# A change to a kernel

A Trainium2 kernel in raw Bass. Each change is traced through the code before it is run; then its result is given, and at the end why.

## The inputs

From the reference program:

~~~python
kernel_name = 'mk_gnn_resnorm_d4_gnn_r8_476dd4'
~~~

The reference program's inputs, by name, type and shape:

~~~text
x: float32 [12500, 32]
src: int32 [400000]
dst: int32 [400000]
edge_attr_2: float32 [400000, 2]
edge_attr_32: float32 [400000, 32]
edge_type_4: int32 [400000]
L0_gnn_W1: float32 [32, 64]
L0_gnn_b1: float32 [64]
L0_gnn_W2: float32 [64, 32]
L0_gnn_b2: float32 [32]
L0_gnn_Wg: float32 [32, 32]
L0_gnn_bg: float32 [32]
L1_gnn_weight: float32 [9, 32, 32]
L1_gnn_root_w: float32 [32, 32]
L1_gnn_root_b: float32 [32]
L2_gnn_w1_W: float32 [32, 32]
L2_gnn_w1_b: float32 [32]
L2_gnn_w2_W: float32 [32, 32]
L2_gnn_w2_b: float32 [32]
L2_gnn_a: float32 [1, 32]
L3_gnn_W1: float32 [96, 64]
L3_gnn_b1: float32 [64]
L3_gnn_W2: float32 [64, 32]
L3_gnn_b2: float32 [32]
~~~

## The kernel

This version passes the check below. Parts that the changes do not touch are left out, as marked.

~~~python
from contextlib import ExitStack
import concourse.bass as bass
from concourse import mybir
F32 = mybir.dt.float32
I32 = mybir.dt.int32
BF16 = mybir.dt.bfloat16
ALU = mybir.AluOpType
ACT = mybir.ActivationFunctionType
AX = mybir.AxisListType
N, E, D, H = 12500, 400000, 32, 64
P = 128
EPP = E // P
NP, NJ = 125, 100
T = 25
SLOTS = 5
LOOPS = EPP // (T * SLOTS)
T1 = 5
# ... lines 18 to 25 stand in the diff
def repeat(eng, count):
    def build(body):
        body(0)
        with eng.Fori(1, count) as i:
            body(i)
    return build
def wait(eng, sem, value):
    if not isinstance(value, int) or value > 0:
        eng.wait_ge(sem, value)
class Chain:
    def __init__(self, eng, sem):
        self.eng, self.sem, self.n, self.base = eng, sem, 0, None
# ... lines 38 to 44 left out
        self.n, self.per = 0, per_iteration
# ... lines 46 to 49 left out
class Pools:
    live = []
    def __init__(self, nc, stack, tag):
        self.nc, self.stack, self.tag = nc, stack, tag
    def sb(self, name, shape, dt=F32):
        return self.stack.enter_context(self.nc.sbuf_tensor(f"{self.tag}_{name}", shape, dt))
    def ps(self, name, shape):
        return self.stack.enter_context(self.nc.psum_tensor(f"{self.tag}_{name}", shape, F32))
    def sem(self, name):
        self.live.append(self.nc.alloc_semaphore(name=f"{self.tag}_{name}"))
        return self.live[-1]
    def sems(self, name, n=SLOTS):
        return [self.sem(f"{name}{k}") for k in range(n)]
# ... lines 63 to 66 left out
def by_partition(ap, parts=P):
    return ap.rearrange("(p t) f -> p t f", p=parts)
def spread(ap, shape):
    return ap.to_broadcast(shape)
def stage_indices(act, src, idx, idx_ready, gathered, tiles, loops):
    @repeat(act, loops)
    def _(i):
        for b in range(SLOTS):
            wait(act, gathered[b], i * (16 * tiles))
            act.activation(idx[:, b, :], src[:, bass.ds(i * (SLOTS * tiles) + b * tiles, tiles)],
                           ACT.Copy).then_inc(idx_ready[b], 1)
# ... lines 78 to 92 left out
def store_running(sp, running, run_rows, scanned, stored, loops):
    @repeat(sp, loops)
    def _(i):
        for b in range(SLOTS):
            wait(sp, scanned[b], i + 1)
            sp.dma_start(run_rows[:, bass.ds(i * (SLOTS * T) + b * T, T), :], running[:, b]).then_inc(stored[b], 16)
# ... lines 99 to 207 stand in the diff
        m = Pools(nc, stack, f"carry{g.phase}")
        g.phase += 1
        ps = m.ps("ps", [P, 4, 512])
        tail_t, state = m.sb("tail_t", [r, P]), m.sb("state", [r, P + 1])
        head = m.sb("head", [P, w])
        tail_max, max_t = m.sb("tail_max", [P, r]), m.sb("max_t", [r, P])
        max_state, drift = m.sb("max_state", [r, P + 1]), m.sb("drift", [r, 2, P])
# ... lines 215 to 222 stand in the diff
            def _(pe):
                if soft:
                    pe.wait_ge(prepared, 1)
                    pe.transpose(ps[0:r, 1, 0:P], tail_max[:, :], g.ident[:, :])
                pe.transpose(ps[0:r, 0, 0:P], tail[:, 0:r], g.ident[:, :]).then_inc(turned, 1)
# ... lines 228 to 230 left out
                pe.transpose(ps[:, 2, 0:r], state[:, 0:P], g.ident[0:r, 0:r]).then_inc(back, 1)
            @block.scalar
            def _(act):
                if soft:
                    act.wait_ge(exp_in, 1)
                    act.activation(drift[:, :, :], drift[:, :, :], ACT.Exp).then_inc(exp_out, 1)
                    act.wait_ge(exp_in, 2)
                    act.activation(fade[:, :], fade[:, :], ACT.Exp).then_inc(exp_out, 1)
            @block.vector
            def _(dve):
# ... lines 241 to 271 left out
                else:
# ... lines 273 to 278 left out
                    dve.scalar_tensor_tensor(head[:, 0:r], ps[:, 2, 0:r], fade[:, 1:2], head[:, 0:r],
                                             ALU.mult, ALU.add).then_inc(head_ok, 1)
            @block.gpsimd
            def _(pool):
                rows = run_dram[0:E + P, 0:w]
                pool.indirect_dma_start(head[:, :], None, rows, bass.IndirectOffsetOnAxis(
                    ap=g.head_idx[:, 0:1], axis=0)).then_inc(head_in, 16)
                pool.wait_ge(head_ok, 1)
# ... lines 287 to 296 stand in the diff
    chain(dve.tensor_scalar(scratch[:, :], scratch[:, :], MAGIC, None, ALU.add))
    chain(dve.tensor_scalar(scratch[:, :], scratch[:, :], -MAGIC, None, ALU.add))
    chain(dve.tensor_copy(high[:, :], scratch[:, :]))
    chain(dve.scalar_tensor_tensor(low[:, :], scratch[:, :], -float(NJ), ids, ALU.mult, ALU.add))
def mark(dve, hot, b, steps, high, low, at):
# ... lines 302 to 305 left out
def count(pe, counts, hot, b):
    for t in range(T):
        last = pe.matmul(counts, hot[:, b, 0:NP, t], hot[:, b, NP:NP + NJ, t], start=False, stop=False,
                         skip_group_check=True)
    return last
def prepare(nc, g, a):
    with ExitStack() as stack:
# ... lines 313 to 315 left out
        nothing = m.sb("nothing", [P, NP], BF16)
# ... lines 317 to 320 left out
        stage, turned, hid = m.sb("stage", [NP, GJ * D]), m.sb("turned", [P, NP]), m.sb("hid", [H + 1, GJ * NP])
        counts = m.ps("counts", [NP, 512])
        turn_ps, hid_ps, h0_ps, small_ps = (m.ps(n, [P, 512]) for n in ("turn_ps", "hid_ps", "h0_ps", "small_ps"))
# ... lines 324 to 456 left out
                def _(i):
                    for b in range(SLOTS):
                        k, n = b % 2, b // 2
                        wait(dve, used[k], i * (3 - k) + n if n else i * (3 - k))
                        mark(dve, hot, k, g.steps, g.high, g.low, i * (SLOTS * T) + b * T).then_inc(marked[k], 1)
# ... lines 462 to 466 left out
                dve.tensor_scalar(g.norm_src[:, :], counts[:, 0:NJ], 1.0, None, ALU.add).then_inc(s["root_in"], 1)
# ... lines 468 to 474 left out
        sent = m.sem("sent")
        with nc.Block() as block:
            @block.sync
            def _(sp):
                for dram, rows in pairs:
                    sp.dma_start(by_partition(dram, NP), rows).then_inc(sent, 16)
                sp.wait_ge(sent, 16 * len(pairs))
def gcn_edges(nc, g):
    with ExitStack() as stack:
        m = Pools(nc, stack, "gcn")
        idx = m.sb("idx", [P, SLOTS, T], I32)
        rows, running = m.sb("rows", [P, SLOTS, T, D]), m.sb("running", [P, SLOTS, T, D])
        hot, nothing = m.sb("hot", [P, 2, NP + NJ, T], BF16), m.sb("nothing", [P, NP], BF16)
# ... lines 488 to 490 left out
        prepared, counted, zeroed, link, ends_in = (m.sem(n) for n in ("prepared", "counted", "zeroed", "link", "ends_in"))
# ... lines 492 to 498 left out
        with nc.Block() as block:
            @block.scalar
            def _(act):
                stage_indices(act, g.src, idx, idx_ready, gathered, T, LOOPS)
            @block.gpsimd
            def _(pool):
                pool.memset(below[:, :], 1.0).then_inc(below_ok, 1)
                pool.wait_ge(below_ok, 1)
                pool.affine_select(out=below[:, :], in_=below[:, :], compare_op=ALU.is_gt, fill=0.0,
                                   base=0, pattern=[[1, NP]], channel_multiplier=-1).then_inc(below_ok, 1)
                gather_rows(pool, g.table[:, 0:D], rows, idx, idx_ready, scanned, gathered, T, LOOPS)
# ... lines 510 to 515 left out
                def _(i):
                    for b in range(SLOTS):
                        sp.dma_start(fill[:, bass.ds(i * (SLOTS * T * D) + b * T * D, T * D)],
                                     zero_slot[:, :]).then_inc(zeroed, 16)
                        wait(sp, scanned[b], i + 1)
                        sp.dma_start(run_rows[:, bass.ds(i * (SLOTS * T) + b * T, T), :],
                                     running[:, b]).then_inc(stored[b], 16)
# ... lines 523 to 530 left out
                def _(i):
                    for b in range(SLOTS):
                        k, n = b % 2, b // 2
                        wait(pe, marked[k], i * (3 - k) + n + 1)
                        count(pe, counts[:, 0:NJ], hot, k).then_inc(used[k], 1)
# ... lines 536 to 544 left out
            def _(dve):
# ... lines 546 to 607 left out
                chain(dve.tensor_scalar(work[:, :], work[:, :], float(E), None, ALU.add))
                chain(dve.tensor_tensor(cum[:, :], cum[:, :], g.deg[:, :], ALU.subtract))
                chain(dve.tensor_tensor(cum[:, :], cum[:, :], work[:, :], ALU.subtract))
                chain(dve.tensor_tensor(cum[:, :], cum[:, :], g.mask[:, :], ALU.mult))
# ... lines 612 to 657 stand in the diff
        idx = m.sb("idx", [P, SLOTS, T1], I32)
        rows = m.sb("rows", [P, SLOTS, T1, K1 * D])
# ... lines 660 to 662 left out
        place = m.sb("place", [P, EPP + T, 2])
        coef = m.sb("coef", [P, T, 2, 3])
        placed, link, scanned, stored, based, halved = (
            m.sem(n) for n in ("placed", "link", "scanned", "stored", "based", "halved"))
        idx_ready, gathered, slot_free = (m.sems(n) for n in ("idx_ready", "gathered", "slot_free"))
        with nc.Block() as block:
# ... lines 669 to 686 left out
            def _(pool):
                gather_rows(pool, g.spline_rows, rows, idx, idx_ready, slot_free, gathered, T1, LOOPS1)
# ... lines 689 to 694 left out
                def _(i):
                    wait(sp, scanned, i + 1)
                    sp.dma_start(run_rows[:, bass.ds(i * T, T), :], running[:, 0]).then_inc(stored, 16)
                sp.wait_ge(stored, 16 * LOOPS1)
            @block.vector
            def _(dve):
# ... lines 701 to 715 left out
                def _(i):
# ... lines 717 to 734 left out
                    for f in range(D):
                        last = dve.tensor_tensor_scan(
                            running[:, 0, :, f], g.keep[:, bass.ds(i * T, T)], msg[:, :, f],
                            running[:, 1, T - 1, f:f + 1], ALU.mult, ALU.add)
                    last.then_inc(scanned, 1)
                    wait(dve, scanned, i + 1)
                    chain(dve.tensor_copy(running[:, 1, T - 1, :], running[:, 0, T - 1, :]))
# ... lines 742 to 773 stand in the diff
        idx = m.sb("idx", [P, SLOTS, T], I32)
        rows, running = m.sb("rows", [P, SLOTS, T, D + 1]), m.sb("running", [P, SLOTS, T, D + 2])
        top, drift, weighted = m.sb("top", [P, T + 1]), m.sb("drift", [P, 2, T]), m.sb("weighted", [P, T, D + 1])
        score = m.sb("score", [P, T])
        idx_ready, gathered, scanned, stored = (m.sems(n) for n in ("idx_ready", "gathered", "scanned", "stored"))
        link, exp_in, exp_out = m.sem("link"), m.sem("exp_in"), m.sem("exp_out")
        with nc.Block() as block:
# ... lines 781 to 785 left out
                def _(i):
                    for b in range(SLOTS):
                        wait(act, gathered[b], (i + 1) * (16 * T))
                        stage_ahead(act, g, idx, idx_ready, T, i + 1, b)
                        wait(act, exp_in, i * SLOTS + b + 1)
                        act.activation(drift[:, :, :], drift[:, :, :], ACT.Exp).then_inc(exp_out, 1)
            @block.gpsimd
            def _(pool):
                gather_rows(pool, g.att_rows, rows, idx, idx_ready, scanned, gathered, T, LOOPS)
            @block.sync
            def _(sp):
                store_running(sp, running, by_partition(g.run[0:E, 0:D + 2]), scanned, stored, LOOPS)
                finish_stores(sp, stored, LOOPS)
            @block.vector
            def _(dve):
# ... lines 801 to 805 left out
                def _(i):
                    chain.loop(i, 8 * SLOTS)
                    for b in range(SLOTS):
                        at = i * (SLOTS * T) + b * T
                        before = (b - 1) % SLOTS
# ... lines 811 to 824 left out
                        wait(dve, scanned[before], i + 1 if b else i)
                        chain(dve.tensor_copy(running[:, b, :, D + 1], top[:, 1:T + 1]))
                        for f in range(D + 1):
                            last = dve.tensor_tensor_scan(
                                running[:, b, :, f], drift[:, 0, :], weighted[:, :, f],
                                running[:, before, T - 1, f:f + 1], ALU.mult, ALU.add)
                        last.then_inc(scanned[b], 1)
                        wait(dve, scanned[b], i + 1)
# ... lines 833 to 887 stand in the diff
    GROUPS = SLOTS * PER
    with ExitStack() as stack:
        m = Pools(nc, stack, "edge_mlp")
        idx = m.sb("idx", [P, SLOTS, T], I32)
        rows = m.sb("rows", [P, SLOTS, T, H])
# ... lines 893 to 899 left out
        (started, turned, turned_sb, product, summed, hid_turned, hid_turned_sb, valued, value_sb, first) = (
            m.sem(n) for n in ("started turned turned_sb product summed hid_turned hid_turned_sb valued value_sb "
                               "first").split())
        with nc.Block() as block:
            @block.sync
            def _(sp):
                places = by_partition(g.fill_rows[0:E, :])
                attrs = by_partition(a["edge_attr_32"])
                run_rows = by_partition(g.run[0:E, 0:D])
# ... lines 909 to 914 left out
                def _(i):
                    for b in range(SLOTS):
                        wait(sp, scanned[b], i + 1)
                        sp.dma_start(run_rows[:, bass.ds(i * (SLOTS * T) + b * T, T), :],
                                     running[:, b]).then_inc(stored[b], 16)
                        load(i, b, (i + 1) * (SLOTS * T) + b * T)
# ... lines 921 to 926 left out
            def _(pool):
                pool.indirect_dma_start(x_dst[:, SLOTS - 1, T - 1, :], None, g.table[:, 0:D],
                                        bass.IndirectOffsetOnAxis(ap=g.first_dst[:, 0:1], axis=0)).then_inc(first, 16)
                gather_rows(pool, g.mlp_rows, rows, idx, idx_ready, scanned, gathered, T, LOOPS)
# ... lines 931 to 1020 left out
            def _(dve):
# ... lines 1022 to 1025 left out
                def _(i):
# ... lines 1027 to 1045 left out
                    def maximum(b):
                        at, before = i * (SLOTS * T) + b * T, (b - 1) % SLOTS
# ... lines 1048 to 1050 left out
                        for f in range(D):
                            last = dve.tensor_tensor_scan(
                                running[:, b, :, f], g.pen[:, bass.ds(at, T)], value[:, b % 2, :, f],
                                running[:, before, T - 1, f:f + 1], ALU.add, ALU.max)
                        last.then_inc(scanned[b], 1)
                    spread_rows(0)
                    for s in range(GROUPS + 5):
                        if s % PER == 0 and s // PER + 1 < SLOTS:
                            spread_rows(s // PER + 1)
                        if 0 <= s - 1 < GROUPS:
                            add_source(s - 1)
                        if 0 <= s - 5 < GROUPS and (s - 5) % PER == PER - 1:
                            maximum((s - 5) // PER)
# ... lines 1064 to 1089 stand in the diff
    g = Globals()
    g.phase = 0
    Pools.live.clear()
    with ExitStack() as stack:
# ... lines 1094 to 1096 left out
        g.ident = m.sb("ident", [P, P])
        g.x = m.sb("x", [NP, NJ, D])
        g.rooted = m.sb("rooted", [NP, NJ, D])
        g.end_idx, g.start_idx, g.node_id = (m.sb(n, [NP, NJ], I32) for n in ("end_idx", "start_idx", "node_id"))
        g.mask, g.pen_node, g.deg = (m.sb(n, [NP, NJ]) for n in ("mask", "pen_node", "deg"))
        g.norm_src = m.sb("norm_src", [NP, NJ])
        g.stat = m.sb("stat", [NP, 2, NJ])
        g.head_idx, g.first_dst, g.iota_e = (m.sb(n, [P, 1], I32) for n in ("head_idx", "first_dst", "iota_e"))
        g.keep_row, g.pen_row = m.sb("keep_row", [D + 2, P]), m.sb("pen_row", [D + 2, P])
        g.tail = m.sb("tail", [P, D + 2])
        g.zeros = m.sb("zeros", [P, D + 2])
        g.score_w = m.sb("score_w", [P, D])
        g.bias = m.sb("bias", [P, 6, H])
        g.wg, g.w_s, g.w_a = (m.sb(n, [P, GJ, D]) for n in ("wg", "w_s", "w_a"))
        g.w_p, g.w_d, g.w_e = (m.sb(n, [P, GJ, H]) for n in ("w_p", "w_d", "w_e"))
        g.w_v = m.sb("w_v", [P, 2, D])
        g.w_y = m.sb("w_y", [P, GJ, (K1 + 1) * D])
        dram = lambda name, shape: nc.dram_tensor(name, shape, F32, kind="Internal").ap()
        g.table = dram("node_rows", (N, D))
        g.spline_rows = dram("spline_rows", (N, K1 * D))
        g.att_rows = dram("att_rows", (N, D + 1))
        g.mlp_rows = dram("mlp_rows", (N, H))
        g.fill_rows = dram("fill_rows", (E + N, D))
# ... lines 1120 to 1122 left out
            g.h0 = f.sb("h0", [NP, NJ, D])
# ... lines 1124 to 1152 left out
        sent = Pools(nc, stack, "spare").sem("sent")
        with nc.Block() as block:
            @block.sync
            def _(sp):
                sp.dma_start(g.run[E:E + P, :], g.zeros[:, 0:D]).then_inc(sent, 16)
                sp.wait_ge(sent, 16)
# ... lines 1159 to 1175 left out
~~~

## The check

Each version is built for the chip and then run in the instruction-level simulator with its race detector on. The run must end, and the outputs must be finite and agree with the reference within bounds. A version can fail by a data race, a semaphore race, a deadlock, NaN or inf, wrong values, a read of memory that it has not written, or a refusal by the build. The simulator fills memory that was never written with NaN and refuses most reads of bytes that still belong to an earlier tile.

## Change 1, to the kernel above

~~~diff
--- before.py
+++ after.py
@@ -18,8 +18,9 @@
 LOOPS1 = EPP // (T1 * SLOTS)
 K1 = 9
 GJ = 4
-UNROLL = 5
-NLOOPS = NJ // (GJ * UNROLL)
+CHUNKS = 5
+CJ = NJ // CHUNKS
+GROUPS = CJ // GJ
 BIG = 1e38
 MAGIC = 12582912.0
 EPS = 1e-5
@@ -99,109 +100,211 @@
 def finish_stores(sp, stored, loops):
     for b in range(SLOTS):
         sp.wait_ge(stored[b], 16 * loops)
-def layer_norm(dve, act, chain, x, tmp, stat, sem_var, sem_std):
-    wide = [NP, NJ, D]
-    chain(dve.tensor_reduce(stat[:, 0, :], x[:, :, :], AX.X, ALU.add))
-    chain(dve.tensor_scalar(stat[:, 0, :], stat[:, 0, :], 1.0 / D, None, ALU.mult))
-    chain(dve.tensor_tensor(x[:, :, :], x[:, :, :], spread(stat[:, 0, :, None], wide), ALU.subtract))
-    chain(dve.tensor_tensor(tmp[:, :, :], x[:, :, :], x[:, :, :], ALU.mult))
-    chain(dve.tensor_reduce(stat[:, 1, :], tmp[:, :, :], AX.X, ALU.add))
-    dve.tensor_scalar(stat[:, 1, :], stat[:, 1, :], 1.0 / D, EPS, ALU.mult, ALU.add).then_inc(sem_var, 1)
-    dve.wait_ge(sem_std, 1)
-    chain(dve.reciprocal(stat[:, 1, :], stat[:, 1, :]))
-    chain(dve.tensor_tensor(x[:, :, :], x[:, :, :], spread(stat[:, 1, :, None], wide), ALU.mult))
-def norm_root(act, stat, sem_var, sem_std):
-    act.wait_ge(sem_var, 1)
-    act.activation(stat[:, 1, :], stat[:, 1, :], ACT.Sqrt).then_inc(sem_std, 1)
-def node_linear(nc, tag, ident, terms, width, sink, table=None):
+def layer_norm(dve, chain, g, cols, tmp, var_ok, std_ok, n, done):
+    wide = [NP, CJ, D]
+    x, mean, var = g.x[:, cols, :], g.stat[:, 0, cols], g.stat[:, 1, cols]
+    chain(dve.tensor_reduce(mean, x, AX.X, ALU.add))
+    chain(dve.tensor_scalar(mean, mean, 1.0 / D, None, ALU.mult))
+    chain(dve.tensor_tensor(x, x, spread(g.stat[:, 0, cols, None], wide), ALU.subtract))
+    chain(dve.tensor_tensor(tmp[:, cols, 0:D], x, x, ALU.mult))
+    chain(dve.tensor_reduce(var, tmp[:, cols, 0:D], AX.X, ALU.add))
+    dve.tensor_scalar(var, var, 1.0 / D, EPS, ALU.mult, ALU.add).then_inc(var_ok, 1)
+    dve.wait_ge(std_ok, n + 1)
+    chain(dve.reciprocal(var, var))
+    dve.tensor_tensor(x, x, spread(g.stat[:, 1, cols, None], wide), ALU.mult).then_inc(done, 1)
+class Linear:
+    def __init__(self, terms, width):
+        self.terms, self.width, self.wide = terms, width, width * GJ > 512
+def node_phase(nc, g, tag, run_rows, rows, before, linear, take, after, finish=None, table=None, sends=(),
+               root_first=None, place=None):
     with ExitStack() as stack:
         m = Pools(nc, stack, tag)
-        nt = len(terms)
-        bank = 512
-        stage = m.sb("stage", [NP, 2, nt, GJ * D])
-        turned = m.sb("turned", [P, 2, nt, NP])
-        turn_ps = m.ps("turn_ps", [P, 2, bank])
-        out_w = bank if width > 128 else width
-        nslot = 1 if width > 128 else 2
-        out_all = m.ps("out_ps", [NP, nslot, GJ * out_w if width > 128 else bank])
-        out_ps = out_all[:, :, 0:GJ * out_w].rearrange("p s (q w) -> p s q w", q=GJ)
-        staged, turned_ps, turned_sb = m.sem("staged"), m.sem("turned_ps"), m.sem("turned_sb")
-        product, taken, sent = m.sem("product"), m.sem("taken"), m.sems("sent", 2)
-        chain_sem = m.sem("chain")
-        row_stage = m.sb("row_stage", [NP, 2, GJ, table[1]]) if table else None
-        sends = {0: 3, 1: 2}
+        fetched, row_sent = m.sems("fetched", CHUNKS), m.sems("row_sent", 2)
+        (link, made, var_ok, std_ok, normed, finished, staged, turned_ps, turned_sb, product, taken, taken_act,
+         sent, root_in, root, placed) = (m.sem(n) for n in (
+             "link made var_ok std_ok normed finished staged turned_ps turned_sb product taken taken_act "
+             "sent root_in root placed").split())
+        kinds = [k for k in (linear, table and table[0]) if k]
+        nt = max([len(k.terms) for k in kinds], default=1)
+        if kinds:
+            stage, turned = m.sb("stage", [NP, 2, nt, GJ * D]), m.sb("turned", [P, 2, nt, NP])
+            turn_ps, small_ps = m.ps("turn_ps", [P, 2, 512]), m.ps("small_ps", [NP, 2, 512])
+        if table:
+            row_stage = m.sb("row_stage", [NP, 2, GJ, table[1].shape[1]])
+        if table and table[0].wide:
+            wide_ps = m.ps("wide_ps", [NP, GJ, 512])
+        jobs = [(c, k, u) for c in range(CHUNKS) for k in kinds for u in range(GROUPS)]
+        def batch(c, kind):
+            return [n for n, (c_, k, _) in enumerate(jobs) if c_ == c and k is kind]
+        def cols_of(n):
+            c, _, u = jobs[n]
+            return slice(c * CJ + u * GJ, c * CJ + (u + 1) * GJ)
+        def before_of(n, wide):
+            return sum(1 for _, k, _ in jobs[:n] if k.wide == wide)
+        def result(n):
+            k = jobs[n][1]
+            if k.wide:
+                return wide_ps[:, :, 0:k.width]
+            return small_ps[:, before_of(n, False) % 2, 0:GJ * k.width].rearrange("p (q w) -> p q w", q=GJ)
+        def table_number(n):
+            return sum(1 for _, k, _ in jobs[:n] if table and k is table[0])
         with nc.Block() as block:
+            @block.gpsimd
+            def _(pool):
+                for c in range(CHUNKS):
+                    for j in range(c * CJ, (c + 1) * CJ):
+                        pool.indirect_dma_start(rows[:, j, :], None, run_rows, bass.IndirectOffsetOnAxis(
+                            ap=g.end_idx[:, j:j + 1], axis=0)).then_inc(fetched[c], 16)
+                if place is not None:
+                    for c in range(CHUNKS):
+                        pool.wait_ge(normed, c + 1)
+                        for j in range(c * CJ, (c + 1) * CJ):
+                            pool.indirect_dma_start(
+                                place, bass.IndirectOffsetOnAxis(ap=g.start_idx[:, j:j + 1], axis=0),
+                                g.x[:, j, :], None).then_inc(placed, 16)
+                    pool.wait_ge(placed, 16 * NJ)
             @block.scalar
             def _(act):
-                @repeat(act, NLOOPS)
-                def _(i):
-                    def put(b):
-                        if b >= 2:
-                            wait(act, turned_ps, i * UNROLL + b - 1)
-                        else:
-                            wait(act, turned_ps, i * UNROLL)
-                        for k, (rows, _) in enumerate(terms):
-                            last = act.activation(
-                                stage[:, b % 2, k, :].rearrange("p (j f) -> p j f", f=D),
-                                rows[:, bass.ds(i * (GJ * UNROLL) + b * GJ, GJ), :], ACT.Copy)
-                        last.then_inc(staged, 1)
-                    put(0)
-                    for b in range(UNROLL):
-                        if b + 1 < UNROLL:
-                            put(b + 1)
-                        wait(act, turned_ps, i * UNROLL + b + 1)
-                        wait(act, product, i * UNROLL + max(b - 1, 0))
-                        act.activation(
-                            turned[:, b % 2, :, :],
-                            turn_ps[:, b % 2, 0:nt * NP].rearrange("p (k n) -> p k n", n=NP),
-                            ACT.Copy).then_inc(turned_sb, 1)
+                if root_first:
+                    act.wait_ge(root_in, 1)
+                    act.activation(root_first, root_first, ACT.Sqrt).then_inc(root, 1)
+                def put(n):
+                    act.wait_ge(turned_ps, n - 1) if n > 1 else None
+                    for k, (tile, _) in enumerate(jobs[n][1].terms):
+                        last = act.activation(stage[:, n % 2, k, :].rearrange("p (j f) -> p j f", f=D),
+                                              tile[:, cols_of(n), :], ACT.Copy)
+                    last.then_inc(staged, 1)
+                def take_wide(n):
+                    act.wait_ge(product, n + 1)
+                    b = table_number(n)
+                    if b >= 2:
+                        act.wait_ge(row_sent[b % 2], 16 * (b // 2))
+                    act.activation(row_stage[:, b % 2, 2:4, :], wide_ps[:, 2:4, 0:K1 * D], ACT.Copy)
+                    at = cols_of(n).start
+                    act.activation(g.rooted[:, at + 2:at + 4, :], wide_ps[:, 2:4, K1 * D:K1 * D + D],
+                                   ACT.Copy).then_inc(taken_act, 1)
+                def turn_rows(c, kind):
+                    ns = batch(c, kind)
+                    put(ns[0])
+                    for n in ns:
+                        if n + 1 in ns:
+                            put(n + 1)
+                        act.wait_ge(turned_ps, n + 1)
+                        act.wait_ge(product, n - 1) if n > 1 else None
+                        k = len(kind.terms)
+                        act.activation(turned[:, n % 2, 0:k, :],
+                                       turn_ps[:, n % 2, 0:k * NP].rearrange("p (k n) -> p k n", n=NP),
+                                       ACT.Copy).then_inc(turned_sb, 1)
+                        if kind.wide and n > ns[0]:
+                            take_wide(n - 1)
+                    if kind.wide:
+                        take_wide(ns[-1])
+                for c in range(CHUNKS):
+                    if linear:
+                        act.wait_ge(made, c + 1)
+                        turn_rows(c, linear)
+                    act.wait_ge(var_ok, c + 1)
+                    cols = slice(c * CJ, (c + 1) * CJ)
+                    act.activation(g.stat[:, 1, cols], g.stat[:, 1, cols], ACT.Sqrt).then_inc(std_ok, 1)
+                    if table:
+                        act.wait_ge(normed, c + 1)
+                        turn_rows(c, table[0])
             @block.tensor
             def _(pe):
-                @repeat(pe, NLOOPS)
-                def _(i):
-                    def turn(b):
-                        wait(pe, staged, i * UNROLL + b + 1)
-                        wait(pe, turned_sb, i * UNROLL + max(b - 1, 0))
-                        for k in range(nt):
-                            last = pe.transpose(turn_ps[:, b % 2, k * NP:(k + 1) * NP], stage[:, b % 2, k, :],
-                                                ident[0:NP, 0:NP])
-                        last.then_inc(turned_ps, 1)
-                    turn(0)
-                    for b in range(UNROLL):
-                        if b + 1 < UNROLL:
-                            turn(b + 1)
-                        wait(pe, turned_sb, i * UNROLL + b + 1)
-                        wait(pe, taken, i * UNROLL + (b if nslot == 1 else max(b - 1, 0)))
-                        per = 1 if width > 128 else GJ
-                        for q in range(0, GJ, per):
-                            for k, (_, w) in enumerate(terms):
-                                last = pe.matmul(out_ps[:, b % nslot, q:q + per, 0:width], turned[:, b % 2, k, :],
-                                                 w[:, q:q + per, :], start=(k == 0), stop=(k == nt - 1))
-                        last.then_inc(product, 1)
+                def turn(n):
+                    pe.wait_ge(staged, n + 1)
+                    pe.wait_ge(turned_sb, n - 1) if n > 1 else None
+                    for k in range(len(jobs[n][1].terms)):
+                        last = pe.transpose(turn_ps[:, n % 2, k * NP:(k + 1) * NP], stage[:, n % 2, k, :],
+                                            g.ident[0:NP, 0:NP])
+                    last.then_inc(turned_ps, 1)
+                for c in range(CHUNKS):
+                    for kind in kinds:
+                        ns = batch(c, kind)
+                        turn(ns[0])
+                        for n in ns:
+                            if n + 1 in ns:
+                                turn(n + 1)
+                            pe.wait_ge(turned_sb, n + 1)
+                            b = before_of(n, kind.wide)
+                            last_term = len(kind.terms) - 1
+                            if kind.wide:
+                                if b:
+                                    pe.wait_ge(taken, n)
+                                    pe.wait_ge(taken_act, b)
+                                for q in range(GJ):
+                                    lanes = slice(D * q, D * q + D)
+                                    for k, (_, w) in enumerate(kind.terms):
+                                        last = pe.matmul(wide_ps[:, q, 0:kind.width], turned[lanes, n % 2, k, :],
+                                                         w[lanes, q, :], start=(k == 0), stop=(k == last_term))
+                            else:
+                                if b >= 2:
+                                    pe.wait_ge(taken, n - 1)
+                                for k, (_, w) in enumerate(kind.terms):
+                                    last = pe.matmul(result(n), turned[:, n % 2, k, :], w[:, :, :],
+                                                     start=(k == 0), stop=(k == last_term))
+                            last.then_inc(product, 1)
             @block.vector
             def _(dve):
-                @repeat(dve, NLOOPS)
-                def _(i):
-                    for b in range(UNROLL):
-                        wait(dve, product, i * UNROLL + b + 1)
-                        if table:
-                            n = len([c for c in range(b) if c % 2 == b % 2])
-                            wait(dve, sent[b % 2], (i * sends[b % 2] + n) * 16)
-                        sink(dve, out_ps[:, b % nslot, :, 0:width], i * (GJ * UNROLL) + b * GJ,
-                             row_stage[:, b % 2] if table else None).then_inc(taken, 1)
-            if table:
-                @block.sync
-                def _(sp):
-                    rows = by_partition(table[0], NP)
-                    @repeat(sp, NLOOPS)
-                    def _(i):
-                        for b in range(UNROLL):
-                            wait(sp, taken, i * UNROLL + b + 1)
-                            sp.dma_start(rows[:, bass.ds(i * (GJ * UNROLL) + b * GJ, GJ), :],
-                                         row_stage[:, b % 2]).then_inc(sent[b % 2], 16)
-                    for s in range(2):
-                        sp.wait_ge(sent[s], 16 * NLOOPS * sends[s])
-def carry(nc, g, kind, run_dram, tail, node_rows):
+                chain = Chain(dve, link)
+                if root_first:
+                    dve.tensor_scalar(root_first, g.deg[:, :], 1.0, None, ALU.add).then_inc(root_in, 1)
+                    dve.wait_ge(root, 1)
+                    chain(dve.reciprocal(root_first, root_first))
+                def tables(c):
+                    for n in batch(c, table[0]):
+                        dve.wait_ge(product, n + 1)
+                        b = table_number(n)
+                        if b >= 2:
+                            dve.wait_ge(row_sent[b % 2], 16 * (b // 2))
+                        if table[0].wide:
+                            dve.tensor_copy(row_stage[:, b % 2, 0:2, :], wide_ps[:, 0:2, 0:K1 * D])
+                            at = cols_of(n).start
+                            last = dve.tensor_copy(g.rooted[:, at:at + 2, :], wide_ps[:, 0:2, K1 * D:K1 * D + D])
+                        else:
+                            last = dve.tensor_tensor(row_stage[:, b % 2], result(n),
+                                                     spread(table[2], [NP, GJ, table[0].width]), ALU.add)
+                        last.then_inc(taken, 1)
+                for c in range(CHUNKS):
+                    cols = slice(c * CJ, (c + 1) * CJ)
+                    dve.wait_ge(fetched[c], 16 * CJ)
+                    before(dve, chain, cols, made)
+                    if table and c:
+                        tables(c - 1)
+                    if linear:
+                        for n in batch(c, linear):
+                            dve.wait_ge(product, n + 1)
+                            take(dve, result(n), cols_of(n)).then_inc(taken, 1)
+                        dve.wait_ge(taken, batch(c, linear)[-1] + 1)
+                    after(dve, chain, cols)
+                    layer_norm(dve, chain, g, cols, rows, var_ok, std_ok, c, normed)
+                    if finish:
+                        dve.wait_ge(normed, c + 1)
+                        finish(dve, chain, cols).then_inc(finished, 1)
+                if table:
+                    tables(CHUNKS - 1)
+            @block.sync
+            def _(sp):
+                for c in range(CHUNKS):
+                    cols = slice(c * CJ, (c + 1) * CJ)
+                    sp.wait_ge(finished if finish else normed, c + 1)
+                    for dram, tile in sends:
+                        sp.dma_start(by_partition(dram, NP)[:, cols, :], tile[:, cols, :]).then_inc(sent, 16)
+                    if table:
+                        for n in batch(c, table[0]):
+                            sp.wait_ge(taken, n + 1)
+                            if table[0].wide:
+                                sp.wait_ge(taken_act, table_number(n) + 1)
+                            b = table_number(n)
+                            sp.dma_start(by_partition(table[1], NP)[:, cols_of(n), :],
+                                         row_stage[:, b % 2]).then_inc(row_sent[b % 2], 16)
+                if sends:
+                    sp.wait_ge(sent, 16 * CHUNKS * len(sends))
+                if table:
+                    total = CHUNKS * GROUPS
+                    sp.wait_ge(row_sent[0], 16 * ((total + 1) // 2))
+                    sp.wait_ge(row_sent[1], 16 * (total // 2))
+def carry(nc, g, kind, run_dram, tail):
     w = {"sum": D, "max": D, "softmax": D + 2}[kind]
     r = {"sum": D, "max": D, "softmax": D + 1}[kind]
     with ExitStack() as stack:
@@ -215,8 +318,8 @@
         new_max, fade = m.sb("new_max", [P, 1]), m.sb("fade", [P, 2])
         turned, scanned, back, exp_in, exp_out = (
             m.sem(x) for x in ("turned", "scanned", "back", "exp_in", "exp_out"))
-        prepared, head_in, head_ok, head_out, fetched, link = (
-            m.sem(x) for x in ("prepared", "head_in", "head_ok", "head_out", "fetched", "link"))
+        prepared, head_in, head_ok, head_out, link = (
+            m.sem(x) for x in ("prepared", "head_in", "head_ok", "head_out", "link"))
         soft = kind == "softmax"
         with nc.Block() as block:
             @block.tensor
@@ -287,10 +390,6 @@
                 pool.indirect_dma_start(rows, bass.IndirectOffsetOnAxis(ap=g.head_idx[:, 0:1], axis=0),
                                         head[:, :], None).then_inc(head_out, 16)
                 pool.wait_ge(head_out, 16)
-                for j in range(NJ):
-                    pool.indirect_dma_start(node_rows[:, j, :], None, rows, bass.IndirectOffsetOnAxis(
-                        ap=g.end_idx[:, j:j + 1], axis=0)).then_inc(fetched, 16)
-                pool.wait_ge(fetched, 16 * NJ)
 def digits(dve, chain, ids, high, low, scratch):
     chain(dve.tensor_scalar(scratch[:, :], ids, 0.5, 1.0 / NJ, ALU.add, ALU.mult))
     chain(dve.tensor_scalar(scratch[:, :], scratch[:, :], -0.5, None, ALU.add))
@@ -612,46 +711,24 @@
                 chain(dve.tensor_tensor(cum[:, :], cum[:, :], work[:, :], ALU.add))
                 chain(dve.tensor_copy(g.start_idx[:, :], cum[:, :]))
 def gcn_nodes(nc, g):
-    wide = [NP, NJ, D]
     with ExitStack() as stack:
         m = Pools(nc, stack, "gcn_n")
-        agg, out = m.sb("agg", wide), m.sb("out", wide)
-        carry(nc, g, "sum", g.run, g.tail, agg)
-        link, root_in, root = m.sem("link"), m.sem("root_in"), m.sem("root")
-        with nc.Block() as block:
-            @block.vector
-            def _(dve):
-                chain = Chain(dve, link)
-                dve.tensor_scalar(g.stat[:, 0, :], g.deg[:, :], 1.0, None, ALU.add).then_inc(root_in, 1)
-                chain(dve.tensor_tensor(agg[:, :, :], agg[:, :, :], spread(g.mask[:, :, None], wide), ALU.mult))
-                chain(dve.tensor_tensor(agg[:, :, :], agg[:, :, :], g.m0[:, :, :], ALU.add))
-                dve.wait_ge(root, 1)
-                chain(dve.reciprocal(g.stat[:, 0, :], g.stat[:, 0, :]))
-                chain(dve.tensor_tensor(agg[:, :, :], agg[:, :, :], spread(g.stat[:, 0, :, None], wide), ALU.mult))
-            @block.scalar
-            def _(act):
-                act.wait_ge(root_in, 1)
-                act.activation(g.stat[:, 0, :], g.stat[:, 0, :], ACT.Sqrt).then_inc(root, 1)
-        def to_out(dve, ps, at, _):
-            return dve.tensor_tensor(out[:, bass.ds(at, GJ), :], ps, spread(g.bias[0:NP, 0:1, 0:D], [NP, GJ, D]), ALU.add)
-        node_linear(nc, "gcn_lin", g.ident, [(agg, g.wg)], D, to_out)
-        link2, var, std = m.sem("link2"), m.sem("var"), m.sem("std")
-        with nc.Block() as block:
-            @block.vector
-            def _(dve):
-                chain = Chain(dve, link2)
-                chain(dve.scalar_tensor_tensor(out[:, :, :], out[:, :, :], 0.0, g.h0[:, :, :], ALU.max, ALU.add))
-                chain(dve.tensor_tensor(g.x[:, :, :], g.x[:, :, :], out[:, :, :], ALU.add))
-                layer_norm(dve, None, chain, g.x, agg, g.stat, var, std)
-            @block.scalar
-            def _(act):
-                norm_root(act, g.stat, var, std)
-    spline_table(nc, g)
-def spline_table(nc, g):
-    def to_table(dve, ps, at, rows):
-        dve.tensor_copy(rows, ps[:, :, 0:K1 * D])
-        return dve.tensor_copy(g.rooted[:, bass.ds(at, GJ), :], ps[:, :, K1 * D:K1 * D + D])
-    node_linear(nc, "spl_tab", g.ident, [(g.x, g.w_y)], (K1 + 1) * D, to_table, (g.spline_rows, K1 * D))
+        agg, out = m.sb("agg", [NP, NJ, D]), m.sb("out", [NP, NJ, D])
+        norm_dst = m.sb("norm_dst", [NP, NJ])
+        wide = [NP, CJ, D]
+        carry(nc, g, "sum", g.run, g.tail)
+        def before(dve, chain, cols, made):
+            chain(dve.tensor_tensor(agg[:, cols, :], agg[:, cols, :], spread(g.mask[:, cols, None], wide), ALU.mult))
+            chain(dve.tensor_tensor(agg[:, cols, :], agg[:, cols, :], g.m0[:, cols, :], ALU.add))
+            dve.tensor_tensor(agg[:, cols, :], agg[:, cols, :], spread(norm_dst[:, cols, None], wide),
+                              ALU.mult).then_inc(made, 1)
+        def take(dve, ps, cols):
+            return dve.tensor_tensor(out[:, cols, :], ps, spread(g.bias[0:NP, 0:1, 0:D], [NP, GJ, D]), ALU.add)
+        def after(dve, chain, cols):
+            chain(dve.scalar_tensor_tensor(out[:, cols, :], out[:, cols, :], 0.0, g.h0[:, cols, :], ALU.max, ALU.add))
+            chain(dve.tensor_tensor(g.x[:, cols, :], g.x[:, cols, :], out[:, cols, :], ALU.add))
+        node_phase(nc, g, "gcn_node", g.run[0:E + P, 0:D], agg, before, Linear([(agg, g.wg)], D), take, after,
+                   table=(Linear([(g.x, g.w_y)], (K1 + 1) * D), g.spline_rows, None), root_first=norm_dst[:, :])
 def spline_edges(nc, g, a):
     with ExitStack() as stack:
         m = Pools(nc, stack, "spln")
@@ -742,32 +819,27 @@
                 chain.end_loop(LOOPS1)
                 chain(dve.tensor_copy(g.tail[:, 0:D], running[:, 1, T - 1, :]))
 def spline_nodes(nc, g):
-    wide = [NP, NJ, D]
     with ExitStack() as stack:
         m = Pools(nc, stack, "spl_n")
-        agg = m.sb("agg", wide)
-        carry(nc, g, "sum", g.run, g.tail, agg)
-        link, var, std = m.sem("link"), m.sem("var"), m.sem("std")
-        table = m.sb("table", [NP, NJ, D + 1])
-        with nc.Block() as block:
-            @block.vector
-            def _(dve):
-                chain = Chain(dve, link)
-                chain(dve.tensor_scalar(g.stat[:, 0, :], g.deg[:, :], 1.0, None, ALU.max))
-                chain(dve.reciprocal(g.stat[:, 0, :], g.stat[:, 0, :]))
-                chain(dve.tensor_tensor(g.stat[:, 0, :], g.stat[:, 0, :], g.mask[:, :], ALU.mult))
-                chain(dve.tensor_tensor(agg[:, :, :], agg[:, :, :], spread(g.stat[:, 0, :, None], wide), ALU.mult))
-                chain(dve.tensor_tensor(agg[:, :, :], agg[:, :, :], g.rooted[:, :, :], ALU.add))
-                chain(dve.tensor_tensor(agg[:, :, :], agg[:, :, :], spread(g.bias[0:NP, 1:2, 0:D], wide), ALU.add))
-                chain(dve.tensor_tensor(g.x[:, :, :], g.x[:, :, :], agg[:, :, :], ALU.add))
-                layer_norm(dve, None, chain, g.x, agg, g.stat, var, std)
-                chain(dve.tensor_copy(table[:, :, 0:D], g.x[:, :, :]))
-                chain(dve.tensor_tensor(agg[:, :, :], g.x[:, :, :], spread(g.score_w[0:NP, None, :], wide), ALU.mult))
-                chain(dve.tensor_reduce(table[:, :, D:D + 1], agg[:, :, :], AX.X, ALU.add))
-            @block.scalar
-            def _(act):
-                norm_root(act, g.stat, var, std)
-        write_rows(nc, "att_tab", [(g.att_rows, table[:, :, :])])
+        agg, table = m.sb("agg", [NP, NJ, D]), m.sb("table", [NP, NJ, D + 1])
+        mean = m.sb("mean", [NP, NJ])
+        wide = [NP, CJ, D]
+        carry(nc, g, "sum", g.run, g.tail)
+        def before(dve, chain, cols, made):
+            chain(dve.tensor_scalar(mean[:, cols], g.deg[:, cols], 1.0, None, ALU.max))
+            chain(dve.reciprocal(mean[:, cols], mean[:, cols]))
+            chain(dve.tensor_tensor(mean[:, cols], mean[:, cols], g.mask[:, cols], ALU.mult))
+            chain(dve.tensor_tensor(agg[:, cols, :], agg[:, cols, :], spread(mean[:, cols, None], wide), ALU.mult))
+        def after(dve, chain, cols):
+            chain(dve.tensor_tensor(agg[:, cols, :], agg[:, cols, :], g.rooted[:, cols, :], ALU.add))
+            chain(dve.tensor_tensor(agg[:, cols, :], agg[:, cols, :], spread(g.bias[0:NP, 1:2, 0:D], wide), ALU.add))
+            chain(dve.tensor_tensor(g.x[:, cols, :], g.x[:, cols, :], agg[:, cols, :], ALU.add))
+        def finish(dve, chain, cols):
+            chain(dve.tensor_copy(table[:, cols, 0:D], g.x[:, cols, :]))
+            chain(dve.tensor_tensor(agg[:, cols, :], g.x[:, cols, :], spread(g.score_w[0:NP, None, :], wide), ALU.mult))
+            return dve.tensor_reduce(table[:, cols, D:D + 1], agg[:, cols, :], AX.X, ALU.add)
+        node_phase(nc, g, "spl_node", g.run[0:E + P, 0:D], agg, before, None, None, after, finish,
+                   sends=[(g.att_rows, table)])
 def attention_edges(nc, g):
     with ExitStack() as stack:
         m = Pools(nc, stack, "attn")
@@ -833,55 +905,29 @@
                 chain.end_loop(LOOPS)
                 chain(dve.tensor_copy(g.tail[:, :], running[:, SLOTS - 1, T - 1, :]))
 def attention_nodes(nc, g):
-    wide = [NP, NJ, D]
     with ExitStack() as stack:
         m = Pools(nc, stack, "att_n")
-        state, agg, out = m.sb("state", [NP, NJ, D + 2]), m.sb("agg", wide), m.sb("out", wide)
-        carry(nc, g, "softmax", g.run, g.tail, state)
-        link, link2, var, std = (m.sem(n) for n in ("link", "link2", "var", "std"))
-        with nc.Block() as block:
-            @block.vector
-            def _(dve):
-                chain = Chain(dve, link)
-                chain(dve.tensor_tensor(g.stat[:, 0, :], state[:, :, D], g.mask[:, :], ALU.mult))
-                chain(dve.scalar_tensor_tensor(g.stat[:, 0, :], g.stat[:, 0, :], 1.0, g.mask[:, :],
-                                               ALU.add, ALU.subtract))
-                chain(dve.reciprocal(g.stat[:, 0, :], g.stat[:, 0, :]))
-                chain(dve.tensor_tensor(g.stat[:, 0, :], g.stat[:, 0, :], g.mask[:, :], ALU.mult))
-                chain(dve.tensor_tensor(agg[:, :, :], state[:, :, 0:D], spread(g.stat[:, 0, :, None], wide), ALU.mult))
-        def to_out(dve, ps, at, _):
-            return dve.tensor_tensor(out[:, bass.ds(at, GJ), :], ps, spread(g.bias[0:NP, 2:3, 0:D], [NP, GJ, D]), ALU.add)
-        node_linear(nc, "att_lin", g.ident, [(agg, g.w_a), (g.x, g.w_s)], D, to_out)
-        with nc.Block() as block:
-            @block.vector
-            def _(dve):
-                chain = Chain(dve, link2)
-                chain(dve.tensor_tensor(agg[:, :, :], spread(g.mask[:, :, None], wide),
-                                        spread(g.bias[0:NP, 3:4, 0:D], wide), ALU.mult))
-                chain(dve.tensor_tensor(out[:, :, :], out[:, :, :], agg[:, :, :], ALU.add))
-                chain(dve.tensor_tensor(g.x[:, :, :], g.x[:, :, :], out[:, :, :], ALU.add))
-                layer_norm(dve, None, chain, g.x, agg, g.stat, var, std)
-            @block.scalar
-            def _(act):
-                norm_root(act, g.stat, var, std)
-    def to_table(dve, ps, at, rows):
-        return dve.tensor_tensor(rows, ps, spread(g.bias[0:NP, 5:6, 0:H], [NP, GJ, H]), ALU.add)
-    node_linear(nc, "mlp_tab", g.ident, [(g.x, g.w_p)], H, to_table, (g.mlp_rows, H))
-    with ExitStack() as stack:
-        m = Pools(nc, stack, "mlp_spread")
-        placed, sent = m.sem("placed"), m.sem("sent")
-        with nc.Block() as block:
-            @block.gpsimd
-            def _(pool):
-                for j in range(NJ):
-                    pool.indirect_dma_start(
-                        g.fill_rows, bass.IndirectOffsetOnAxis(ap=g.start_idx[:, j:j + 1], axis=0),
-                        g.x[:, j, :], None).then_inc(placed, 16)
-                pool.wait_ge(placed, 16 * NJ)
-            @block.sync
-            def _(sp):
-                sp.dma_start(by_partition(g.table[:, 0:D], NP), g.x[:, :, :]).then_inc(sent, 16)
-                sp.wait_ge(sent, 16)
+        state, agg, out = m.sb("state", [NP, NJ, D + 2]), m.sb("agg", [NP, NJ, D]), m.sb("out", [NP, NJ, D])
+        share = m.sb("share", [NP, NJ])
+        wide = [NP, CJ, D]
+        carry(nc, g, "softmax", g.run, g.tail)
+        def before(dve, chain, cols, made):
+            chain(dve.tensor_tensor(share[:, cols], state[:, cols, D], g.mask[:, cols], ALU.mult))
+            chain(dve.scalar_tensor_tensor(share[:, cols], share[:, cols], 1.0, g.mask[:, cols], ALU.add, ALU.subtract))
+            chain(dve.reciprocal(share[:, cols], share[:, cols]))
+            chain(dve.tensor_tensor(share[:, cols], share[:, cols], g.mask[:, cols], ALU.mult))
+            dve.tensor_tensor(agg[:, cols, :], state[:, cols, 0:D], spread(share[:, cols, None], wide),
+                              ALU.mult).then_inc(made, 1)
+        def take(dve, ps, cols):
+            return dve.tensor_tensor(out[:, cols, :], ps, spread(g.bias[0:NP, 2:3, 0:D], [NP, GJ, D]), ALU.add)
+        def after(dve, chain, cols):
+            chain(dve.tensor_tensor(agg[:, cols, :], spread(g.mask[:, cols, None], wide),
+                                    spread(g.bias[0:NP, 3:4, 0:D], wide), ALU.mult))
+            chain(dve.tensor_tensor(out[:, cols, :], out[:, cols, :], agg[:, cols, :], ALU.add))
+            chain(dve.tensor_tensor(g.x[:, cols, :], g.x[:, cols, :], out[:, cols, :], ALU.add))
+        node_phase(nc, g, "att_node", g.run[0:E + P, 0:D + 2], state, before, Linear([(agg, g.w_a), (g.x, g.w_s)], D),
+                   take, after, table=(Linear([(g.x, g.w_p)], H), g.mlp_rows, g.bias[0:NP, 5:6, 0:H]),
+                   sends=[(g.table, g.x)], place=g.fill_rows)
 def mlp_edges(nc, g, a):
     GE = 5
     PER = T // GE
@@ -1064,26 +1110,19 @@
                 dve.wait_ge(scanned[SLOTS - 1], LOOPS)
                 dve.tensor_copy(g.tail[:, 0:D], running[:, SLOTS - 1, T - 1, :])
 def mlp_nodes(nc, g, out):
-    wide = [NP, NJ, D]
     with ExitStack() as stack:
         m = Pools(nc, stack, "mlp_n")
-        top = m.sb("top", wide)
-        carry(nc, g, "max", g.run, g.tail, top)
-        link, var, std = m.sem("link"), m.sem("var"), m.sem("std")
-        with nc.Block() as block:
-            @block.vector
-            def _(dve):
-                chain = Chain(dve, link)
-                chain(dve.tensor_tensor(top[:, :, :], top[:, :, :], spread(g.mask[:, :, None], wide), ALU.mult))
-                chain(dve.tensor_tensor(top[:, :, :], top[:, :, :], spread(g.pen_node[:, :, None], wide), ALU.add))
-                chain(dve.tensor_tensor(top[:, :, :], top[:, :, :], spread(g.bias[0:NP, 4:5, 0:D], wide), ALU.add))
-                chain(dve.tensor_tensor(top[:, :, :], top[:, :, :], g.x[:, :, :], ALU.max))
-                chain(dve.tensor_tensor(g.x[:, :, :], g.x[:, :, :], top[:, :, :], ALU.add))
-                layer_norm(dve, None, chain, g.x, top, g.stat, var, std)
-            @block.scalar
-            def _(act):
-                norm_root(act, g.stat, var, std)
-        write_rows(nc, "result", [(out, g.x[:, :, :])])
+        top = m.sb("top", [NP, NJ, D])
+        wide = [NP, CJ, D]
+        carry(nc, g, "max", g.run, g.tail)
+        def before(dve, chain, cols, made):
+            chain(dve.tensor_tensor(top[:, cols, :], top[:, cols, :], spread(g.mask[:, cols, None], wide), ALU.mult))
+            chain(dve.tensor_tensor(top[:, cols, :], top[:, cols, :], spread(g.pen_node[:, cols, None], wide), ALU.add))
+            chain(dve.tensor_tensor(top[:, cols, :], top[:, cols, :], spread(g.bias[0:NP, 4:5, 0:D], wide), ALU.add))
+        def after(dve, chain, cols):
+            chain(dve.tensor_tensor(top[:, cols, :], top[:, cols, :], g.x[:, cols, :], ALU.max))
+            chain(dve.tensor_tensor(g.x[:, cols, :], g.x[:, cols, :], top[:, cols, :], ALU.add))
+        node_phase(nc, g, "mlp_node", g.run[0:E + P, 0:D], top, before, None, None, after, sends=[(out, g.x)])
 class Globals:
     pass
 def graph_layers(nc, a, out, stop=99):
~~~

### Trace

1. The diff in order.
- Constants: `UNROLL`/`NLOOPS` give way to `CHUNKS = 5`, `CJ = 20`, `GROUPS = 5`.
- `layer_norm` works on one chunk of columns; `norm_root` and `node_linear` go.
- `Linear` and `node_phase` arrive. PSUM: `turn_ps` (2 banks), `small_ps` (2), `wide_ps` (4). SBUF: `stage`, `turned`, `row_stage`. 23 semaphores.
- `carry` loses its node gather and `fetched`.
- `gcn_nodes`, `spline_nodes`, `attention_nodes` and `mlp_nodes` become callbacks with private `norm_dst`, `mean`, `share`. `spline_table` and the `mlp_spread` block go.

2. Job order. In the gcn phase, chunk 0 has linear jobs 0..4 and table jobs 5..9; chunk 1 has 10..14 and 15..19; the last job is 49. PE and ACT follow this order. DVE runs `before(c)`, `tables(c - 1)`, the linear takes of c, then `after` and the norm. Its `taken` increments therefore go 0..4, 5..9, 10..14, and the last `tables(CHUNKS - 1)` gives 45..49. So `taken >= n` does mean that jobs 0..n-1 were taken.

3. Does the lagging `tables` make a cycle? After chunk 0's norm, ACT passes `normed >= 1` and starts job 5. DVE waits for `fetched[1]`, which Pool issues with no wait, runs `before(1)` and raises `made` to 2, then waits for `product >= 6`. PE's job 5 needs `taken >= 5`, already reached by the linear takes. Job 6 needs `taken >= 6` and `taken_act >= 1`; ACT runs `take_wide(5)` after filling `turned` for job 6, and that wait is `product >= 6`, which job 5 meets. Job 9's ACT half is the trailing `take_wide(ns[-1])`. ACT then passes `made >= 2`. Job 10 has small index 5, so PE waits for `taken >= 9`, met by DVE's table takes. No cycle closes, and the last chunk works the same way without a following `before`.

4. The transpose ring. `put(n)` waits `turned_ps >= n - 1`, so the stage slot of n-2 has been read. `turn(n)` waits `turned_sb >= n - 1`, so ACT has read bank n%2 of job n-2. Filling `turned` waits `product >= n - 1`, so PE has used job n-2's slot. For n = 0 and 1 nothing is reused. At a batch edge, such as n = 5, the needed values 4 belong to finished jobs. ACT's reads and PE's writes therefore stay in different banks or are ordered.

5. Result banks. The small jobs alternate by `before_of(n, False) % 2`. In attention every job is small, and `taken >= n - 1` frees the slot of n-2. In gcn the previous small user is earlier still. For wide jobs, DVE reads banks 0 and 1, ACT banks 2 and 3, and PE waits on both. The Trainium skill's PSUM page treats two engines in one bank and quadrant as a collision; here the two readers are in different banks. Eight banks are all that PSUM has; `carry` releases its four when its own stack closes, before `node_phase` opens.

6. The row-tiled product. `turned[lanes, n % 2, k, :]` is [32, 125], `w[lanes, q, :]` is [32, 320], and the output is 320 fp32, 1280 bytes, in bank q. Starts are 0, 32, 64 and 96. The skill's TensorE page accepts row positions 0/32/64/96, and the PSUM page asks that different row tiles not share a bank; each q has its own. A next job cannot reach bank q before both takes. Is the result the same? Stage columns are j*32 + f, so after the transpose group q sits in rows 32q..32q+31. The old K=128 product for output q could mean one node's row only if other rows of `w_y[:, q, :]` were zero. The slice keeps the needed rows. The fill of `w_y` is left out, and whether the builder infers position 96 unaided is not printed.

7. `row_stage`. Both writers wait `row_sent[b % 2] >= 16 * (b // 2)`. b = 2 needs 16, sent for b = 0; b = 3 needs 16 on the other semaphore; b = 24 needs 192, sent for the twelve even jobs 0..22. SP waits for `taken >= n + 1` and, when wide, `taken_act >= table_number(n) + 1`. The final 13 and 12 sends match 25 jobs. Each slot has one DMA in flight on its semaphore. The `g.rooted` halves, `at:at+2` and `at+2:at+4`, are disjoint.

8. Gathers. `fetched[c]` is reached by exactly 20 DMAs, 320, and one semaphore per chunk keeps another chunk's partial increments from filling it. The removed `pool.wait_ge(fetched, ...)` is replaced by DVE's wait before `before`. The head row's scatter is waited with `head_out` in `carry` before its block ends.

9. Chunk data. In gcn, `tmp` is `agg`; ACT's reads of it precede `product`, which DVE has awaited. In attention `tmp` is `state[:, cols, 0:D]`, whose last read belongs to `before`, ahead of `made`. `g.x` is staged for `w_s` before `after` overwrites it, and the same product waits cover it. The takes into `out` close with `taken >= batch(...)[-1] + 1`. Other chunks touch other columns.

10. Norm. DVE raises `var_ok`, ACT waits c+1, takes the root and raises `std_ok`; DVE waits n+1. The last multiply raises `normed`, and `finish` waits for it before reading `g.x`. `finish` writes `agg` after the norm has finished with it. SP waits for `finished`, which follows the chained copy into `table`.

11. Arithmetic. gcn keeps (agg*mask + m0)*norm; `norm_dst` is deg+1, rooted, inverted, before its first use. Spline keeps agg*mean + rooted + bias. Attention's `share` repeats the old four operations. mlp adds the same penalties and bias before the max. No value changes.

12. Phases without matmul. `kinds` is empty, `default=1` serves `nt`, no PSUM is allocated, and `result` is never called. The PE program is empty. `if root_first:` tests an access pattern; its truth value is not printed, though an ordinary object is true.

13. Pool and names. Placement waits `normed >= c + 1` and reads chunk columns that nothing rewrites; total 1600 is awaited. `mlp_edges` sets its own local `GROUPS`, so the new global does not reach it. Whether left-out lines use `UNROLL` or `NLOOPS` cannot be seen. Semaphore recycling is also in left-out lines: per-phase count for gcn is 10 + 23 = 33 against 11 + 3 + 8 + 3 + 8 = 33 before, while spline and mlp rise from about 15 to 33.

14. Space. gcn's largest new company is 9216 bytes of `row_stage` beside two 12800-byte tiles, less than the 32000-byte `rows` of the mlp edge phase alone. No SBUF limit is approached on the printed tiles.

15. Weighing. No fault follows from the printed lines. The riskiest new access is PE's rewrite of `wide_ps` read by two engines, closed by `pe.wait_ge(taken, n)` with `pe.wait_ge(taken_act, b)`. The remaining doubts are build matters: the operand start at partition 96 and the semaphore total. The forecast is a pass.

Verdict before the run: it passes the check (chance of passing: 72 in 100).

### Result

The version passed the check.

## Why change 1 passed

A near version failed with a data race:

~~~text
PsumBankConflict: PSUM bank conflict (core 0): DVE READ(gcn_node_wide_ps) and the earlier Activation READ(gcn_node_wide_ps) both use PSUM bank 4, partitions 0-31, and nothing orders them: the earlier instruction is Activation instruction #294 and engine DVE is only synchronized with Activation instructions through #290.
Prior Instruction I-2884 : ACT Activation out=[dt.float32@g_rooted_set:[[3200, 125], [1, 128]]] in=[dt.float32@gcn_node_wide_ps_set+288:[[2048, 125], [512, 4], [1, 32]], 0, 1, 0] func=ActivationFunctionType.Copy  update:S[gcn_node_taken_act]++1
[cut]
~~~

From that version to this one:

~~~diff
--- before.py
+++ after.py
@@ -181,5 +181,6 @@
                         act.wait_ge(row_sent[b % 2], 16 * (b // 2))
                     act.activation(row_stage[:, b % 2, 2:4, :], wide_ps[:, 2:4, 0:K1 * D], ACT.Copy)
-                    act.activation(g.rooted[:, cols_of(n), :], wide_ps[:, :, K1 * D:K1 * D + D],
+                    at = cols_of(n).start
+                    act.activation(g.rooted[:, at + 2:at + 4, :], wide_ps[:, 2:4, K1 * D:K1 * D + D],
                                    ACT.Copy).then_inc(taken_act, 1)
                 def turn_rows(c, kind):
@@ -258,5 +259,7 @@
                             dve.wait_ge(row_sent[b % 2], 16 * (b // 2))
                         if table[0].wide:
-                            last = dve.tensor_copy(row_stage[:, b % 2, 0:2, :], wide_ps[:, 0:2, 0:K1 * D])
+                            dve.tensor_copy(row_stage[:, b % 2, 0:2, :], wide_ps[:, 0:2, 0:K1 * D])
+                            at = cols_of(n).start
+                            last = dve.tensor_copy(g.rooted[:, at:at + 2, :], wide_ps[:, 0:2, K1 * D:K1 * D + D])
                         else:
                             last = dve.tensor_tensor(row_stage[:, b % 2], result(n),
~~~

The easiest place to break is the evacuation of `wide_ps`, because ACT and DVE both empty it after the same `product` increment and neither waits for the other. The change keeps them in different banks. ACT reads `wide_ps[:, 2:4, 0:K1 * D]` and `wide_ps[:, 2:4, K1 * D:K1 * D + D]`; DVE reads the same two column ranges of `0:2`. Each q fills one 512-float bank. PE rewrites only after `pe.wait_ge(taken, n)` and `pe.wait_ge(taken_act, b)`.

In the near version ACT copied the last columns with `wide_ps[:, :, K1 * D:K1 * D + D]`, which covers all four banks. The message prints that access: offset 288, `[512, 4], [1, 32]`, conflicting in bank 4 with a DVE read of `wide_ps`. With `turn_ps` and `small_ps` two banks each, bank 4 is likely q = 0. Its DVE partner is likely the `row_stage` copy, the only DVE read of `wide_ps` there. The two reads touch different columns, so only the bank rule makes them conflict. The Trainium skill's PSUM page agrees: ScalarE and VectorE reads of one bank and quadrant collide, whichever columns they touch. Before change 1, `node_linear` read its result on DVE alone, so no second reader existed.

On a chip. No chip run of this version is shown, and a pass in the simulator leaves that open.

The trace in hindsight. The forecast was right. Step 5 decided it: "DVE reads banks 0 and 1, ACT banks 2 and 3, and PE waits on both".

Step 3 is false at "PE's job 5 needs `taken >= 5`": `before_of(5, True)` is 0, so `if b:` skips both waits. Step 14 is false at "less than the 32000-byte `rows`": 9216 + 2 × 12800 = 34816, which is more. Step 5 is too wide at "In gcn the previous small user is earlier still": that holds only for the first two linear jobs of a chunk, and for the others, such as job 12, the slot's previous user is job n-2, which `taken >= n - 1` also covers.

Steps 6, 12 and 13 left doubts on unseen lines or builder behaviour: the fill of `w_y`, the start at partition 96, the truth of `root_first`, the `UNROLL` uses and the semaphore total. The pass settles these for the build and simulator.

To carry over. When the emptying of a PSUM tile is split between ScalarE and VectorE with no wait between them, list every bank each one reads, side columns included: two reads of different columns in one bank and quadrant already conflict.
